# A change to a kernel

A Trainium2 kernel in raw Bass. Each change is traced through the code before it is run; then its result is given, and at the end why.

## The inputs

From the reference program:

~~~python
kernel_name = 'mk_perceiver_d1_seqx_r2_f9faf3'
~~~

The reference program's inputs, by name, type and shape:

~~~text
x: float32 [16, 64, 512]
ctx_1024: float32 [16, 512, 512]
L0_xattn_Wq: float32 [512, 1024]
L0_xattn_bq: float32 [1024]
L0_xattn_Wk: float32 [512, 1024]
L0_xattn_bk: float32 [1024]
L0_xattn_Wv: float32 [512, 1024]
L0_xattn_bv: float32 [1024]
L0_xattn_Wo: float32 [1024, 512]
L0_xattn_bo: float32 [512]
L0_xattn_ln_gamma: float32 [512]
L0_xattn_ln_beta: float32 [512]
L0_attn_Wq: float32 [512, 512]
L0_attn_bq: float32 [512]
L0_attn_Wk: float32 [512, 512]
L0_attn_bk: float32 [512]
L0_attn_Wv: float32 [512, 512]
L0_attn_bv: float32 [512]
L0_attn_Wo: float32 [512, 512]
L0_attn_bo: float32 [512]
L0_ffn_W1: float32 [8, 512, 2048]
L0_ffn_b1: float32 [8, 2048]
L0_ffn_W2: float32 [8, 2048, 512]
L0_ffn_b2: float32 [8, 512]
L0_ffn_Wr: float32 [512, 8]
L0_ffn_br: float32 [8]
~~~

## The kernel

This version passes the check below. Parts that the changes do not touch are left out, as marked.

~~~python
from contextlib import ExitStack
import numpy as np
import concourse.bass as bass
from concourse import mybir
F32 = mybir.dt.float32
F32R = mybir.dt.float32r
BF16 = mybir.dt.bfloat16
U32 = mybir.dt.uint32
I32 = mybir.dt.int32
ALU = mybir.AluOpType
ACT = mybir.ActivationFunctionType
AX = mybir.AxisListType.X
KB = 1024
P = 128
class Stage:
    def __init__(self, sem, step):
        self.sem, self.step, self.count = sem, step, 0
# ... lines 18 to 20 left out
class Program:
# ... lines 22 to 27 left out
    def stage(self, name, step):
        if name not in self.stages:
            self.stages[name] = Stage(self.stack.enter_context(self.nc.semaphore(name)), step)
        return self.stages[name]
    def run(self, engine, stage, waits, emit, step=1):
        if isinstance(stage, tuple):
            assert self.optional is None
            stages = tuple(self.stage(x, step) for x in stage)
            self.lists[engine].append((tuple(w for w in waits if w), emit, stages))
            return tuple(x.ticket() for x in stages)
        s = self.stage(stage, 16 if engine == "sync" else step)
        before = s.count
        t = s.ticket()
        item = (tuple(w for w in waits if w), emit, s)
        if self.optional is None:
            self.lists[engine].append(item)
        else:
            self.optional[1][engine].append(item)
            self.optional[2][engine].setdefault(stage, [s, before, 0])[2] += s.step
        return t
# ... lines 48 to 60 left out
    def emit_all(self, block):
# ... lines 62 to 66 left out
        def items(eng, reached, values, todo):
            for waits, fn, stage in todo:
                if callable(waits):
                    with eng.If(waits(values)):
                        items(eng, dict(reached), values, fn)
                    with eng.Else():
                        for s, before, n in stage:
                            if before:
                                eng.wait_ge(s.sem, before)
                            if s.step == 16:
                                src, dst = self.skip_copies[s]
                                eng.dma_start(dst, src).then_inc(s.sem, n)
# ... lines 79 to 85 left out
                elif isinstance(stage, tuple):
                    for s, ins in zip(stage, fn(eng)):
                        ins.then_inc(s.sem, s.step)
                elif fn is not None:
                    fn(eng).then_inc(stage.sem, stage.step)
# ... lines 91 to 96 left out
def perceiver_block(nc, a, out):
    B, TB, D = 16, 64, 512
    T = B * TB
    NT = T // P
    KD = D // P
# ... lines 102 to 104 left out
    NJ = HV // P
    NKT = NKEY // P
    H2, HD2 = 16, 32
    E, HID = 8, 2048
    NI = HID // P
# ... lines 110 to 112 left out
    with ExitStack() as stack:
        pg = Program(nc, stack)
        run = pg.run
        base = -(-nc.sbuf_base // 64) * 64
        def place(name, kb, shape, dt=F32):
            return nc.alloc_sbuf_tensor_at(name, shape, dt, offset=base + int(kb * KB))
        psum = stack.enter_context(nc.psum_tensor("psum", [P, 8, 512], F32))
        bank = [psum[:, i, :] for i in range(8)]
        small_at = [0]
        def small(name, shape, dt=F32):
            kb = small_at[0]
            n = int(np.prod(shape[1:])) * (2 if dt == BF16 else 4)
            small_at[0] += -(-n // 32) / 32
            assert small_at[0] <= 3
            return place(name, kb, shape, dt)
        ident = small("ident", [P, P])
        b1c = small("b1c", [P, E * NI])
        wT = small("wT", [E, P])
        bqc = small("bqc", [P, NJ])
        bqs = small("bqs", [P, NJ])
        bkc = small("bkc", [P, NJ])
        mv = small("mv", [P, NT, 2])
        rstd = small("rstd", [P, NT])
        nmr = small("nmr", [P, NT])
        bst = small("bst", [P, 4, 6])
        mv2 = small("mv2", [P, 4, 2])
        rstd2 = small("rstd2", [P, 4, 2])
        mhalf = small("mhalf", [P, 2])
        smn, ssum, srec = (small(n, [P, 3]) for n in ("smn", "ssum", "srec"))
        mx2, sm2, rc2 = (small(n, [P, 2, 8]) for n in ("mx2", "sm2", "rc2"))
        wgt = small("wgt", [P, NT, E])
# ... lines 144 to 152 stand in the diff
        ctx = [[place(f"ctx{r}{i}", o + 16 * r + 8 * i, [P, KD, NKEY], F32R) for i in range(2)] for r in range(2)]
        xs = place("xs", o + 16, [P, NT, D])
        xnT = [place(f"xnT{i}", o + 32 + 16 * i, [P, KD, T], F32R) for i in range(2)]
        Wq = [place(f"Wq{i}", o + 64 + 16 * i, [P, KD, HV], F32R) for i in range(2)]
        qbd = [[place(f"qbd{r}{i}", o + 32 + 8 * r + 4 * i, [P, NJ, P], F32R) for i in range(2)] for r in range(2)]
        kT = [[place(f"kT{r}{i}", o + 48 + 4 * r + 2 * i, [P, NKEY], F32R) for i in range(2)] for r in range(2)]
        V = [place(f"V{r}", o + 56 + 8 * r, [P, NKT, 512]) for r in range(3)]
        Pr = [place(f"Pr{r}", o + 80 + 2 * r, [P, NKEY]) for r in range(2)]
        PT = [place(f"PT{r}", o + 84 + 2 * r, [P, NKEY]) for r in range(2)]
        bvb = place("bvb", o + 88, [P, HV])
        Wo = [place(f"Wo{i}", c0 + 64 + 16 * i, [P, NJ, D], F32R) for i in range(2)]
        oT = [[place(f"oT{r}{i}", o + 8 * r + 4 * i, [P, NJ, P], F32R) for i in range(2)] for r in range(2)]
        x1 = place("x1", c0 + 32, [P, NT, D])
        bob = place("bob", c0 + 48, [P, D])
        gab = place("gab", c0 + 50, [P, D])
        beb = place("beb", c0 + 52, [P, D])
        xr = [place(f"xr{r}", c0 + 54 + 2 * r, [P, D]) for r in range(2)]
        ya = [place(f"ya{r}", c0 + 58 + 2 * r, [P, D]) for r in range(2)]
        nxc = place("nxc", c0 + 62, [P, D])
        nxall = place("nxall", c0, [P, 2 * KD, T], F32R)
        Wa = [[place(f"Wa{w}{i}", o + 16 + 16 * w + 8 * i, [P, KD, D], F32R) for i in range(2)] for w in range(4)]
        s0 = c0 + 48
        absb = [place(f"absb{w}", s0 + 2 * w, [P, D]) for w in range(4)]
        cosb = place("cosb", s0 + 8, [P, D])
        sinb = place("sinb", s0 + 10, [P, D])
        nx2 = place("nx2", s0 + 12, [P, D])
        wrp = place("wrp", s0 + 14, [P, KD, P])
        r0 = s0 + 16
        x2c = place("x2c", s0 + 20, [P, KD, P])
        qk = [place(f"qk{w}", s0 + 22 + 2 * w, [P, D]) for w in range(2)]
        rtmp = [place(f"rtmp{w}", s0 + 26 + 2 * w, [P, D]) for w in range(2)]
        vn = [place(f"vn{r}", s0 + 30 + 2 * r, [P, D]) for r in range(2)]
        kT2 = [place(f"kT2{r}", s0 + 34 + 2 * r, [P, KD, P]) for r in range(2)]
        P2 = [place(f"P2{r}", s0 + 38 + 2 * r, [P, 8, TB]) for r in range(2)]
        PT2 = [place(f"PT2{r}", s0 + 42 + 2 * r, [P, D]) for r in range(2)]
        s1 = o
        qbd2 = [place(f"qbd2{r}", s1 + 8 * r, [P, 2, 8, P]) for r in range(2)]
        s2 = o + 80
        Vbd = [place(f"Vbd{r}", s2 + 4 * r, [P, 2, 4, P]) for r in range(2)]
        o2f = place("o2f", s2 + 8, [P, 4, P])
        o2 = [place(f"o2{i}", s2 + 10 + 2 * i, [P, 4, P], F32R) for i in range(2)]
        TW = 256
# ... lines 195 to 201 stand in the diff
        rank = place("rank", r0 + 1, [P, NW, NT * E])
        rowdata = place("rowdata", r0 + 2, [P, NT, E, 6], BF16)
        rank0 = place("rank0", r0 + 2.75, [P, NT * E])
        wrest = place("wrest", r0 + 3, [P, NT, E])
        rowcol = place("rowcol", r0 + 3.25, [P, NT, 6])
        dump = place("dump", r0 + 3.5, [P, NC])
        found = place("found", r0 + 3.5 + 1 / 32, [P, NC, 6])
        rowid = place("rowid", r0 + 3.5 + 3 / 32, [P, 4, NC])
        count = place("count", r0 + 3.5 + 4 / 32, [P, E], I32)
        gidx = [place(f"gidx{r}", r0 + 3.5 + (5 + r) / 32, [P, NC], U32) for r in range(3)]
        sidx = [place(f"sidx{r}", r0 + 3.5 + (8 + r) / 32, [P, NC], U32) for r in range(3)]
# ... lines 213 to 220 stand in the diff
        hs = [[place(f"hs{r}{i}", e0 + 2 + 2 * r + i, [P, TW], F32R) for i in range(2)] for r in range(3)]
        ys = [place(f"ys{r}", e0 + 8 + 2 * r, [P, D]) for r in range(2)]
        onehot = place("onehot", e0 + 12, [P, NT, TW], BF16)
        def dma(stage, dst, src, *waits):
            return run("sync", stage, waits, lambda e: e.dma_start(dst, src))
        def copy_act(stage, dst, src, *waits, **kw):
            return run("scalar", stage, waits, lambda e: e.activation(dst, src, ACT.Copy, **kw))
        def tt(engine, stage, dst, x, y, op, *waits):
            return run(engine, stage, waits, lambda e: e.tensor_tensor(dst, x, y, op))
        def products(stage, dst, pairs, *waits):
            def emit(e):
                for n, (l, r) in enumerate(pairs):
                    mm = e.matmul(dst, l, r, start=n == 0, stop=n == len(pairs) - 1)
                return mm
            return run("tensor", stage, waits, emit)
        def split_pairs(lhs, rhs):
            return [p for (lh, ll), (rh, rl) in zip(lhs, rhs) for p in ((lh, rh), (lh, rl), (ll, rh))]
        def transposes(stage, dst, srcs, *waits):
            def emit(e):
                for n, s in enumerate(srcs):
# ... lines 241 to 257 stand in the diff
            t = run("vector", "ln_small", [*waits, ln_used.get(ring)], lambda e: e.bn_stats(st, src))
            t = run("vector", "ln_small", [t], lambda e: e.bn_aggr(m, st))
            t = run("vector", "ln_small", [t], lambda e: e.tensor_scalar(r[:, 0:1], m[:, 1:2], EPS, None, ALU.add))
            return tt("gpsimd", "ln_pow", r[:, 0:1], r[:, 0:1], mhalf[:, 0:1], ALU.pow, t, t_mhalf)
        ln_used = {}
# ... lines 263 to 269 stand in the diff
        t_mhalf = run("gpsimd", "mhalf", [], lambda e: e.memset(mhalf[:], -0.5))
        t_ident = dma("const_ident", ident[:], a["ident"])
        x_got = [dma(f"x_loaded{h}", xs[:, 2 * h:2 * h + 2, :], x_in[:, 2 * h:2 * h + 2, :]) for h in range(4)]
        for dst, name in ((bqc, "bq"), (bkc, "bk"), (b1c, "b1")):
            t_cols = dma("const_columns", dst[:], a[name])
        t_bqs = run("vector", "bq_scaled", [t_cols], lambda e: e.tensor_scalar(bqs[:], bqc[:], SCALE1, None, ALU.mult))
        t_wq = [load_split(a["Wq"][k * P:(k + 1) * P, :], Wq[0][:, k, :], Wq[1][:, k, :], "vector" if k % 2 else "gpsimd") for k in range(KD)]
        def load_ctx(b, *waits):
# ... lines 278 to 282 left out
        def x_stats(h):
# ... lines 284 to 286 left out
            s = slice(2 * h, 2 * h + 2)
# ... lines 288 to 296 left out
        def x_turn(t):
            tr = transposes("xnT_psum", bank[t % 2], [xs[:, t, k * P:(k + 1) * P] for k in range(KD)],
                            xn_done[t], t_ident, bank_read.get(t % 2))
            src = bank[t % 2].rearrange("p (k q) -> p k q", k=KD)
            dst = [x[:, :, t * P:(t + 1) * P] for x in xnT]
            hi = copy_act("xnT_hi", dst[0], src, tr)
            bank_read[t % 2] = xnT_done[t] = tt("vector", "xnT_lo", dst[1], src, dst[0], ALU.subtract, hi)
        q_evac = [None, None]
        def project_q(half, j):
# ... lines 306 to 308 left out
            ps = products("q_psum", bank[2 + n % 2],
# ... lines 310 to 322 left out
        for w, src in (("v", "Wv"), ("k", "Wk")):
# ... lines 324 to 345 left out
        NS = B * NJ
# ... lines 347 to 378 left out
        def project_k(n):
# ... lines 380 to 386 left out
            hi = run("scalar", "k_hi", [ps, t_cols, s_done.get(n - 2), a_done], lambda e: e.activation(
# ... lines 388 to 444 left out
        k_last, v_last = kp_done[NS - 1], vp_done[NS - 1]
        b_done = pv_done[NS - 1]
        for dst, name in ((bob, "bo"), (gab, "gamma"), (beb, "beta")):
            t_cvec = dma("const_c", dst[:], a[name].partition_broadcast(P), k_last)
        t_wa = []
        def load_wa(n):
            w, c = divmod(n, 2)
            src = a[("aWq", "aWk", "aWv", "aWo")[w]].rearrange("(k p) n -> p k n", p=P)
            cs = slice(2 * c, 2 * c + 2)
            t_wa.append(load_split(src[:, cs, :], Wa[w][0][:, cs, :], Wa[w][1][:, cs, :], "gpsimd", b_done, k_last))
        oT_done, oT_read, c_read, ya_read, ya_pre, x1_pre, x1_done = {}, {}, {}, {}, {}, {}, {}
        xr_got, c_psum, nxc_read, nx_done = {}, {}, {}, {}
        ctx0_free = [kp_done[NS - NJ - 1], vp_done[NS - NJ - 1]]
        def c_split(t):
            r, ts = t % 2, slice(t * P, (t + 1) * P)
            hi = copy_act("oT_hi", oT[r][0][:], QO[:, :, ts], o_done[2 * NJ * (t + 1) - 1], oT_read.get(t - 2), *ctx0_free)
            oT_done[t] = tt("vector", "oT_lo", oT[r][1][:], QO[:, :, ts], oT[r][0][:], ALU.subtract, hi)
# ... lines 462 to 469 stand in the diff
            r = t % 2
            c_psum[t] = products("c_psum", bank[r], split_pairs([pair(oT[r], slice(None), j) for j in range(NJ)],
                                                               [pair(Wo, slice(None), j) for j in range(NJ)]),
                                 oT_done[t], *t_wo, c_read.get(t - 2), k_free[r])
            oT_read[t] = c_psum[t]
        ya_stat, x1_stat = {}, {}
        def c_sum(t):
            r = t % 2
            c_read[t] = tt("vector", "c_sum", ya[r][:], bank[r], ya[r][:], ALU.add, ya_pre[t], c_psum[t])
# ... lines 479 to 488 stand in the diff
            n = ln_apply("nx_done", x1[:, t, :], nxc[:], 2 + r, x1_stat[t], nxc_read.get(t - 1))
# ... lines 490 to 497 stand in the diff
            if t + 1 < NT:
                c_split(t + 1)
            if t < NT:
                c_product(t)
                load_wa(t)
            if 0 <= t - 2 < NT:
# ... lines 504 to 509 stand in the diff
                c_sum(t)
        c_done = [x1_done[NT - 1], c_psum[NT - 1], nxc_read[NT - 1], nx_done[NT - 1]]
        c_end = [x1_done[NT - 1], c_psum[NT - 1], nxc_read[NT - 1]]
        for w in range(4):
            t_d = dma("const_d", absb[w][:], a[("abq", "abk", "abv", "abo")[w]].partition_broadcast(P), *c_end)
        t_d = dma("const_d", cosb[:], a["cos"], *c_end)
        t_d = dma("const_d", sinb[:], a["sin"], *c_end)
        for r in range(2):
            t_z2 = run("gpsimd", "d_zero", c_end, lambda e, r=r: e.memset(qbd2[r][:], 0.0))
        for r in range(2):
            t_z2 = run("gpsimd", "d_zero", c_end + [b_done], lambda e, r=r: e.memset(Vbd[r][:], 0.0))
        t_zw = run("gpsimd", "d_zero", c_end, lambda e: e.memset(wrp[:], 0.0))
        t_e = dma("const_e", brb[:], a["br"].partition_broadcast(P))
        t_e = dma("const_e", wrp[:, :, 0:E], a["Wr"].rearrange("(k p) e -> p k e", p=P), t_zw)
        t_e = dma("const_e", b2s[:], a["b2"], b_done)
        for dst, name in ((iota, "iota"), (before, "before"), (ones, "ones"), (rowcol, "rowcol"), (dump, "dump")):
            t_e = dma("const_e", dst[:], a[name], *c_end)
        free = {i: list(c_done) for i in range(8)}
        qkv_psum, rope_done, v2_ready, vbd_ready, qb_ready, kt2_ready, qk_read = {}, {}, {}, {}, {}, {}, {}
        s2_psum, p2_ready, p2_read, pt2_ready, o2_psum, o2_ready, o2_read, x2_done = {}, {}, {}, {}, {}, {}, {}, {}
        o2f_read = {}
        acc = x1
        def qkv_pairs(t, w):
            ts = slice(t * P, (t + 1) * P)
# ... lines 534 to 537 left out
        def d_products(w, t, ts):
            big = qkv_pairs(t, w) if t is not None else []
            narrow = score_pairs(ts, w) if ts is not None else []
            def emit(e):
                last = [None, None]
# ... lines 543 to 550 left out
            if big:
                waits += [nx_done[t], *t_wa[2 * w:2 * w + 2], *free[w]]
            if narrow:
                waits += [qb_ready[ts], kt2_ready[ts], *free[5 + w]]
            got = dict(zip(stages, run("tensor", tuple(stages), waits, emit)))
            if big:
                qkv_psum[t, w] = got["qkv_psum"]
            if narrow:
                s2_psum[ts, w] = got["s2_psum"]
        def wide(v):
            return v.unsqueeze(2).to_broadcast([P, 8, TB])
        def d_softmax_a(t, b2):
            sv = bank[5 + b2].rearrange("p (j k) -> p j k", j=8)
            m = mx2[:, b2, :]
            x = run("vector", "s2_max", [s2_psum[t, b2]], lambda e: e.tensor_reduce(m, sv, AX, ALU.max))
            x = tt("vector", "s2_shift", P2[b2][:], sv, wide(m), ALU.subtract, x, p2_read.get(b2))
            free[5 + b2] = [x]
            p2_ready[t, b2] = run("scalar", "s2_exp", [x], lambda e: e.activation(P2[b2][:], P2[b2][:], ACT.Exp, scale=SCALE2))
        def d_softmax_b(t, b2):
            s, rc = sm2[:, b2, :], rc2[:, b2, :]
# ... lines 571 to 576 stand in the diff
            xe, te, se = (v.rearrange("p (c two) -> p c two", two=2) for v in (qk[w][:], rtmp[w][:], sinb[:]))
            tt("vector", "rope_sin", te[:, :, 0], xe[:, :, 1], se[:, :, 0], ALU.mult, x, rope_done.get(w))
            m = tt("vector", "rope_sin", te[:, :, 1], xe[:, :, 0], se[:, :, 1], ALU.mult, x, rope_done.get(w))
            rope_done[w] = tt("gpsimd", "rope_cos", qk[w][:], qk[w][:], cosb[:], ALU.mult, m)
        def d_rope(w):
            rope_done[w] = tt("vector", "rope_done", qk[w][:], qk[w][:], rtmp[w][:], ALU.add, rope_done[w])
        def d_v(t):
            r = t % 2
            v = tt("vector", "v2_done", vn[r][:], bank[2], absb[2][:], ALU.add, qkv_psum[t, 2], t_d, vbd_ready.get(t - 2))
            free[2] = [v]
            for b2 in range(2):
                for j2 in range(2):
                    vbd_ready[t] = dma(f"vbd_loaded{r}", Vbd[r][64 * j2:64 * j2 + 64, b2, :, 64 * j2:64 * j2 + 64],
                                       vn[r][64 * b2:64 * b2 + 64, :].rearrange("p (j z) -> p j z", j=4)[:, :, 64 * j2:64 * j2 + 64],
                                       v, t_z2, o2_psum.get((t - 2, 1)))
        def d_turn(t):
            r = t % 2
            for w in range(2):
                tr = transposes("qkT_psum", bank[3 + w], [qk[w][:, g * P:(g + 1) * P] for g in range(4)], rope_done[w], *free[3 + w])
                qk_read[w] = tr
                if w == 0:
                    src = bank[3].rearrange("p (g b q) -> p b g q", g=4, b=2)
                    for h in range(4):
                        rs = slice(32 * h, 32 * h + 32)
                        dst = qbd2[r][rs, :, h // 2:8:2, 64 * (h % 2):64 * (h % 2) + 64]
# ... lines 602 to 606 left out
        def d_turn_p(t, b2):
# ... lines 608 to 610 left out
            free[3 + b2] = [pt2_ready[t, b2]]
        def d_weigh(t):
            for b2 in range(2):
                def emit(e, b2=b2):
                    for g in range(4):
                        mm = e.matmul(bank[1 + b2][:, g * P:(g + 1) * P], Vbd[t % 2][:, b2, g, :], PT2[b2][:, g * P:(g + 1) * P], start=True, stop=True)
                    return mm
                o2_psum[t, b2] = run("tensor", "o2_psum", [pt2_ready[t, b2], vbd_ready[t], *free[1 + b2]], emit)
            both = psum[:, 1:3, :].rearrange("p b (g h q) -> p b g h q", g=4, h=2)
            for h in range(4):
                rs = slice(32 * h, 32 * h + 32)
                c = copy_act("o2_copy", o2f[rs, :, :].rearrange("p g (b q) -> p b g q", b=2), both[rs, :, :, h % 2, :], o2_psum[t, 1], o2f_read.get(t - 1))
            free[1], free[2] = [c], [c]
            hi = copy_act("o2_hi", o2[0][:], o2f[:], c, o2_read.get(t - 1))
            o2_ready[t] = o2f_read[t] = tt("vector", "o2_lo", o2[1][:], o2f[:], o2[0][:], ALU.subtract, hi)
        def d_out(t):
            ps = products("d_psum", bank[0], split_pairs([pair(o2, slice(None), g) for g in range(4)],
# ... lines 628 to 650 stand in the diff
            ex_done = run("scalar", "route_exp", [x], lambda e: e.activation(ex, lg, ACT.Exp, bias=ng[:, 0:1]))
            m = run("vector", "route", [x], lambda e: e.tensor_scalar(mk, lg, top[:, 1:2], None, ALU.is_ge))
            m = run("vector", "route", [m], lambda e: e.tensor_copy(maskb[:, t, :], mk))
            x = tt("vector", "route", ex, ex, mk, ALU.mult, ex_done, m)
# ... lines 655 to 742 stand in the diff
        xgT_read, xgT_ready, idx_ready, gathered, xg_read, ys_stored, scattered = {}, {}, {}, {}, {}, {}, [None]
        onehot_ready, onehot_read = [None], [None]
        state = {"h": 0, "g_last": {}, "hs_last": {}, "hs_read": {}}
        def buffer_of(e, k):
            return e % 2 if k == 0 else 2
        def find_a(e_, k):
            for t in range(NT):
                col = t * E + e_
                x = run("vector", "onehot", [t_rank, onehot_read[0], *(d_done if onehot_read[0] is None else [])],
                        lambda e, t=t, col=col: e.tensor_scalar(onehot[:, t, :], iota[:], rank[:, k, col:col + 1], None, ALU.is_equal))
            onehot_ready[0] = x
        def find_b(e_, k):
            r = buffer_of(e_, k)
            def emit(e):
                for c in range(NC):
                    for t in range(NT):
                        mm = e.matmul(bank[5][:, 8 * c:8 * c + 6], onehot[:, t, c * P:(c + 1) * P], rowdata[:, t, e_, :],
                                      start=t == 0, stop=t == NT - 1)
                return mm
            ps = run("tensor", "found_psum", [onehot_ready[0], t_rowdata, *found_free[0]], emit)
            onehot_read[0] = ps
            x = run("vector", "found", [ps], lambda e: e.tensor_copy(found[:], bank[5][:, 0:8 * NC].rearrange("p (c z) -> p c z", c=NC)[:, :, 0:6]))
            found_free[0] = [x]
            f = lambda z: found[:, :, z]
            old = [gathered.get(r), scattered[0]]
            row = run("vector", "found", [x], lambda e: e.scalar_tensor_tensor(rowid[:, 0, :], f(0), float(P), f(1), ALU.mult, ALU.add))
            w = tt("vector", "found", rowid[:, 1, :], f(2), f(3), ALU.add, x)
            u = tt("vector", "found", rowid[:, 2, :], f(5), dump[:], ALU.mult, x)
            g = run("vector", "found", [row, *old], lambda e: e.tensor_copy(gidx[r][:], rowid[:, 0, :]))
            v = tt("vector", "found", rowid[:, 3, :], rowid[:, 0, :], dump[:], ALU.add, row)
            w = tt("vector", "found", gw[r][:], rowid[:, 1, :], f(4), ALU.add, w, *ys_stored.values())
# ... lines 774 to 787 stand in the diff
                lo = tt("vector", "xgT_lo", dst[1], src, dst[0], ALU.subtract, hi)
                xt_free[c] = [lo]
            xgT_ready[e_, k] = lo
        def up(e_, k, i):
            r = buffer_of(e_, k)
            n = state["h"]
            state["h"] += 1
            bk = bank[n % 3]
            ps = products("h_psum", bk[:, 0:TW], split_pairs([(Wh[i][0][:, q * P:(q + 1) * P], Wh[i][1][:, q * P:(q + 1) * P]) for q in range(KD)],
                                                            [pair(xgT[r], slice(None), q) for q in range(KD)]),
                          w_slot[e_, i], xgT_ready[e_, k], *h_free[n % 3])
            xgT_read[r] = ps
            col = e_ * NI + i
            g = run("scalar", "gelu", [ps, state["g_last"].get(n % 2), t_cols, *(d_done if n < 2 else [])],
                    lambda e: e.activation(gl[n % 2][:], bk[:, 0:TW], ACT.Gelu, bias=b1c[:, col:col + 1]))
            h_free[n % 3] = [g]
            hi = run("vector", "h_hi", [g, state["hs_read"].get(n % 3), *(d_done if n < 3 else [])],
# ... lines 805 to 808 left out
        def down(e_, k, i, n):
            r = buffer_of(e_, k)
            hr = hs[n % 3]
            def emit(e):
                for c in range(NC):
                    for m, (x, y) in enumerate(((0, 0), (0, 1), (1, 0))):
                        mm = e.matmul(bank[3 + c][:], hr[x][:, c * P:(c + 1) * P], Wh[i][y][:, 512:1024],
                                      start=i == 0 and m == 0, stop=i == NI - 1 and m == 2)
                return mm
            ps = run("tensor", "y_psum", [state["hs_last"][n % 3], *(sum(y_free.values(), []) if i == 0 else [])], emit)
            state["hs_read"][n % 3] = ps
            slot_read[e_, i] = ps
            if i == NI - 1:
                last = scattered[0]
                for c in range(NC):
                    s = run("scalar", "y_done", [ps, idx_ready[e_, k], ys_stored.get(c), *(d_done if e_ == 0 else [])],
                            lambda e, c=c: e.activation(ys[c][:], bank[3 + c][:], ACT.Copy, scale=gw[r][:, c:c + 1]))
                    y_free[c] = [s]
                    scattered[0] = run("gpsimd", "out_added", [s, last, out_seeded[0]], lambda e, c=c: e.indirect_dma_start(
                        out, bass.IndirectOffsetOnAxis(sidx[r][:, c:c + 1], 0), ys[c][:], None, compute_op=ALU.add), step=16)
                for c in range(NC):
                    ys_stored[c] = scattered[0]
        def expert_tile(e_, k, between):
            ns = {}
            for i in range(NI + 1):
                if i < NI:
                    ns[i] = up(e_, k, i)
                if i >= 1:
                    down(e_, k, i - 1, ns[i - 1])
                    if k == 0 and e_ + 1 < E:
# ... lines 839 to 854 stand in the diff
            pg.load_value("rows", ("tensor", "vector", "scalar", "gpsimd"), count[0:1, e_:e_ + 1], T, t_count)
            pg.begin_optional(lambda v: v["rows"] > TW)
            expert_tile(e_, 1, {})
            pg.end_optional()
            pg.begin_optional(lambda v: v["rows"] > 2 * TW)
            for k in range(2, NW):
                find_a(e_, k)
                find_b(e_, k)
                find_c(e_, k)
                expert_tile(e_, k, {})
            pg.end_optional()
            if e_ + 1 < E:
                n_ = e_ + 1
                expert_tile(e_, 0, {1: [lambda: find_a(n_, 0)], 3: [lambda: find_b(n_, 0)], 6: [lambda: find_c(n_, 0)],
                                    8: [lambda: find_a(n_, 1)], 10: [lambda: find_b(n_, 1)], 13: [lambda: find_c(n_, 1)]})
            else:
                expert_tile(e_, 0, {})
# ... lines 872 to 887 left out
def routing_tables():
    bf16 = mybir.dt.np(BF16)
    rowcol = np.zeros((128, 8, 6), np.float32)
# ... lines 891 to 900 left out
def kernel(**inputs):
# ... lines 902 to 904 left out
    E, D, HID = g["L0_ffn_W1"].shape
# ... lines 906 to 930 left out
~~~

## The check

Each version is built for the chip and then run in the instruction-level simulator with its race detector on. The run must end, and the outputs must be finite and agree with the reference within bounds. A version can fail by a data race, a semaphore race, a deadlock, NaN or inf, wrong values, a read of memory that it has not written, or a refusal by the build. The simulator fills memory that was never written with NaN and refuses most reads of bytes that still belong to an earlier tile.

## Change 1, to the kernel above

~~~diff
--- before.py
+++ after.py
@@ -144,9 +144,10 @@
         brb = small("brb", [P, E])
         rt = small("rt", [P, 6, E])
         maskb = small("maskb", [P, NT, E], BF16)
+        maskc = small("maskc", [P, NT, E], BF16)
         c0 = 3
         QO = place("QO", c0, [P, NJ, T])
-        raw = [place(f"raw{i}", c0 + 96 + 4 * i, [P, 1024]) for i in range(3)]
+        raw = [place(f"raw{i}", c0 + (96 if i < 3 else 20) + 4 * i, [P, 1024]) for i in range(6)]
         Wk = [place(f"Wk{i}", c0 + 32 + 16 * i, [P, KD, HV], F32R) for i in range(2)]
         Wv = [place(f"Wv{i}", c0 + 64 + 16 * i, [P, KD, HV], F32R) for i in range(2)]
         o = c0 + 108
@@ -195,7 +196,7 @@
         NC = TW // P
         NW = T // TW
         xgT = [[place(f"xgT{r}{i}", c0 + 8 * r + 4 * i, [P, KD, TW], F32R) for i in range(2)] for r in range(3)]
-        xg = [place(f"xg{r}", c0 + 24 + 2 * r, [P, D]) for r in range(2)]
+        xg = [place(f"xg{r}", c0 + (24 if r < 2 else 40) + 2 * r, [P, D]) for r in range(4)]
         iota = place("iota", r0, [P, TW], BF16)
         before = place("before", r0 + 0.5, [P, P], BF16)
         ones = place("ones", r0 + 0.75, [P, P], BF16)
@@ -213,8 +214,9 @@
         gw = [place(f"gw{r}", r0 + 3.5 + (11 + r) / 32, [P, NC]) for r in range(3)]
         x2n_dram = nc.dram_tensor("x2n_rows", (T, D), F32).ap()
         b2s = place("b2s", s2 + 14, [E, D])
-        slots = [(kb, kb + 4) for kb in ([o + 16 + 8 * i for i in range(8)] + [o, o + 8] + [s0, s0 + 8] + [s0 + 20 + 8 * i for i in range(3)])]
+        slots = [(kb, kb + 4) for kb in ([o + 16 + 8 * i for i in range(6)] + [o, o + 8, s0, s0 + 28, s0 + 36])]
         slots.append((s0 + 44, c0 + 28))
+        slots += [(kb, kb + 4) for kb in (o + 64, o + 72, s0 + 8, s0 + 20)]
         Wh = [[place(f"Wh{n}{i}", kb[i], [P, 1024], F32R) for i in range(2)] for n, kb in enumerate(slots)]
         e0 = o + 80
         gl = [place(f"gl{r}", e0 + r, [P, TW]) for r in range(2)]
@@ -241,17 +243,17 @@
                     mm = e.transpose(dst[:, n * P:(n + 1) * P], s, ident[:])
                 return mm
             return run("tensor", stage, waits, emit)
-        raw_used = [None] * 3
-        raw_n = [0]
+        raw_used = [None] * 6
+        ring = {"next": 0, "size": 3}
         def load_split(src, hi, lo, lo_engine, *waits):
-            n = raw_n[0]
-            raw_n[0] += 1
-            r = raw[n % 3]
+            n = ring["next"]
+            ring["next"] = (n + 1) % ring["size"]
+            r = raw[n]
             shaped = r[:] if len(src.shape) == 2 else r[:].rearrange("p (a b) -> p a b", a=src.shape[1])
-            got = dma(f"raw_loaded{n % 3}", shaped, src, raw_used[n % 3])
+            got = dma(f"raw_loaded{n}", shaped, src, raw_used[n])
             h = copy_act("split_hi", hi, shaped, got, *waits)
             t = tt(lo_engine, f"split_lo_{lo_engine}", lo, shaped, hi, ALU.subtract, h)
-            raw_used[n % 3] = t
+            raw_used[n] = t
             return t
         def ln_stats(src, ring, *waits):
             st, m, r = bst[:, ring, :], mv2[:, ring, :], rstd2[:, ring, :]
@@ -263,7 +265,7 @@
         def ln_apply(stage, src, dst, ring, *waits):
             m, r = mv2[:, ring, :], rstd2[:, ring, :]
             t = run("vector", "ln_small", waits, lambda e: e.scalar_tensor_tensor(r[:, 1:2], m[:, 0:1], -1.0, r[:, 0:1], ALU.mult, ALU.mult))
-            t = run("vector", stage, [t], lambda e: e.tensor_scalar(dst, src, r[:, 0:1], r[:, 1:2], ALU.mult, ALU.add))
+            t = run("scalar", stage, [t], lambda e: e.activation(dst, src, ACT.Identity, bias=r[:, 1:2], scale=r[:, 0:1]))
             ln_used[ring] = t
             return t
         x_in = a["x"].rearrange("(t p) d -> p t d", p=P)
@@ -462,8 +464,8 @@
         def c_before(t):
             r = t % 2
             xr_got[t] = dma(f"xr_loaded{r}", xr[r][:], x_in[:, t, :], k_last, ya_pre.get(t - 2), x1_pre.get(t - 2))
-            x = run("vector", "c_res", [xr_got[t], ya_read.get(t - 2), k_last], lambda e: e.tensor_scalar(
-                ya[r][:], xr[r][:], rstd[:, t:t + 1], nmr[:, t:t + 1], ALU.mult, ALU.add))
+            x = run("scalar", "c_res", [xr_got[t], ya_read.get(t - 2), k_last], lambda e: e.activation(
+                ya[r][:], xr[r][:], ACT.Identity, bias=nmr[:, t:t + 1], scale=rstd[:, t:t + 1]))
             ya_pre[t] = tt("gpsimd", "c_bias", ya[r][:], ya[r][:], bob[:], ALU.add, x, t_cvec)
             x1_pre[t] = tt("gpsimd", "c_beta", x1[:, t, :], xr[r][:], beb[:], ALU.add, xr_got[t], t_cvec)
         def c_product(t):
@@ -479,10 +481,10 @@
             ya_stat[t] = ln_stats(ya[r][:], r, c_read[t])
         def c_scale(t):
             r = t % 2
-            y = run("vector", "c_norm", [ya_stat[t]], lambda e: e.tensor_scalar(ya[r][:], ya[r][:], mv2[:, r, 0:1], rstd2[:, r, 0:1], ALU.subtract, ALU.mult))
-            ln_used[r] = y
-            y = tt("vector", "c_norm", ya[r][:], ya[r][:], gab[:], ALU.mult, y)
-            x1_done[t] = ya_read[t] = tt("vector", "x1_done", x1[:, t, :], ya[r][:], x1[:, t, :], ALU.add, y, x1_pre[t])
+            y = run("vector", "c_norm", [c_read[t], ya_stat[t]], lambda e: e.scalar_tensor_tensor(
+                ya[r][:], ya[r][:], mv2[:, r, 0:1], gab[:], ALU.subtract, ALU.mult))
+            x1_done[t] = ya_read[t] = ln_used[r] = run("vector", "x1_done", [y, x1_pre[t]], lambda e: e.scalar_tensor_tensor(
+                x1[:, t, :], ya[r][:], rstd2[:, r, 0:1], x1[:, t, :], ALU.mult, ALU.add))
             x1_stat[t] = ln_stats(x1[:, t, :], 2 + r, x1_done[t])
         def c_normal(t):
             r, ts = t % 2, slice(t * P, (t + 1) * P)
@@ -490,8 +492,11 @@
             tr = transposes("nxT_psum", bank[2 + r], [nxc[:, k * P:(k + 1) * P] for k in range(KD)], n, nx_done.get(t - 2), v_free[r])
             nxc_read[t] = tr
             src = bank[2 + r].rearrange("p (k q) -> p k q", k=KD)
-            hi = copy_act("nxT_hi", nxall[:, 0:KD, ts], src, tr, oT_done[t])
-            nx_done[t] = tt("vector", "nxT_lo", nxall[:, KD:2 * KD, ts], src, nxall[:, 0:KD, ts], ALU.subtract, hi)
+            nx_hi[t] = copy_act("nxT_hi", nxall[:, 0:KD, ts], src, tr, oT_done[t])
+        nx_hi = {}
+        def c_normal_lo(t):
+            src, ts = bank[2 + t % 2].rearrange("p (k q) -> p k q", k=KD), slice(t * P, (t + 1) * P)
+            nx_done[t] = tt("vector", "nxT_lo", nxall[:, KD:2 * KD, ts], src, nxall[:, 0:KD, ts], ALU.subtract, nx_hi[t])
         c_split(0)
         c_before(0)
         for t in range(NT + 3):
@@ -504,6 +509,8 @@
                 c_normal(t - 2)
             if 0 <= t - 1 < NT:
                 c_scale(t - 1)
+            if 0 <= t - 2 < NT:
+                c_normal_lo(t - 2)
             if t + 1 < NT:
                 c_before(t + 1)
             if t < NT:
@@ -571,6 +578,7 @@
             x = run("vector", "s2_sum", [p2_ready[t, b2]], lambda e: e.tensor_reduce(s, P2[b2][:], AX, ALU.add))
             x = run("vector", "s2_sum", [x], lambda e: e.reciprocal(rc, s))
             p2_ready[t, b2] = tt("vector", "p2_done", P2[b2][:], P2[b2][:], wide(rc), ALU.mult, x)
+        x1_bias = {}
         def d_bias(t, w):
             x = tt("vector", "qk_done", qk[w][:], bank[w], absb[w][:], ALU.add, qkv_psum[t, w], t_d, qk_read.get(w))
             free[w] = [x]
@@ -628,23 +636,26 @@
                                                         [pair(Wa[3], slice(None), g) for g in range(4)]),
                           o2_ready[t], *t_wa[6:8], *free[0])
             o2_read[t] = ps
-            xb = tt("gpsimd", "x1_bias", x1[:, t, :], x1[:, t, :], absb[3][:], ALU.add, *c_done, t_d)
-            x2_done[t] = tt("vector", "x2_done", x1[:, t, :], bank[0], x1[:, t, :], ALU.add, ps, xb)
+            x2_done[t] = tt("vector", "x2_done", x1[:, t, :], bank[0], x1[:, t, :], ALU.add, ps, x1_bias[t])
             free[0] = [x2_done[t]]
             x2_stat[t] = ln_stats(x1[:, t, :], t % 2, x2_done[t])
         x2_stat, x2n_stored, x2T_psum, x2T_ready, lg_psum, wgt_done, acc_mm, out_seeded = {}, {}, {}, {}, {}, {}, {}, [None]
         def d_normal(t):
             n = ln_apply("e_norm", x1[:, t, :], nx2[:], t % 2, x2_stat[t], x2T_psum.get(t - 1), x2n_stored.get(t - 1))
             x2n_stored[t] = dma("x2n_stored", x2n_dram[t * P:(t + 1) * P, :], nx2[:], n)
-            tr = transposes("x2T_psum", bank[7], [nx2[:, k * P:(k + 1) * P] for k in range(KD)], n, *free[7])
+            x2n_done[t] = n
+        x2n_done = {}
+        def d_turn_x2(t):
+            tr = transposes("x2T_psum", bank[7], [nx2[:, k * P:(k + 1) * P] for k in range(KD)], x2n_done[t], *free[7])
             x2T_psum[t] = tr
             x2T_ready[t] = copy_act("x2T_done", x2c[:], bank[7].rearrange("p (k q) -> p k q", k=KD), tr, lg_psum.get(t - 1))
             free[7] = [x2T_ready[t]]
-        def route(t):
+        def logits(t):
             ps = products("lg_psum", bank[7][:, 0:P], [(x2c[:, k, :], wrp[:, k, :]) for k in range(KD)], x2T_ready[t], t_e, *free[7])
             lg_psum[t] = ps
+        def route(t):
             lg, top, ex, mk, sm, ng = (rt[:, i, :] for i in range(6))
-            x = tt("vector", "route", lg, bank[7][:, 0:E], brb[:], ALU.add, ps, t_e, wgt_done.get(t - 1))
+            x = tt("vector", "route", lg, bank[7][:, 0:E], brb[:], ALU.add, lg_psum[t], t_e, wgt_done.get(t - 1))
             free[7] = [x]
             x = run("vector", "route", [x], lambda e: e.max(top, lg))
             x = run("vector", "route", [x], lambda e: e.tensor_scalar(ng[:, 0:1], top[:, 0:1], -1.0, None, ALU.mult))
@@ -655,88 +666,124 @@
             x = run("vector", "route", [x], lambda e: e.tensor_reduce(sm[:, 0:1], ex, AX, ALU.add))
             x = run("vector", "route", [x], lambda e: e.reciprocal(sm[:, 1:2], sm[:, 0:1]))
             wgt_done[t] = run("vector", "route", [x], lambda e: e.tensor_scalar(wgt[:, t, :], ex, sm[:, 1:2], None, ALU.mult))
+        def route_data(t):
+            if t + 1 < NT:
+                seen[t + 1] = (tt("vector", "seen", maskc[:, t + 1, :], maskc[:, t, :], maskb[:, t, :], ALU.add, wgt_done[t], seen[t]))
+            x = wgt_done[t]
+            rest = wgt
+            for k in range(3):
+                part = rowdata[:, t, :, 2 + k]
+                x = run("vector", "rowdata", [x, rowdata0], lambda e, rest=rest, part=part: e.tensor_copy(part, rest[:, t, :]))
+                if k < 2:
+                    x = tt("vector", "rowdata", wrest[:, t, :], rest[:, t, :], part, ALU.subtract, x)
+                    rest = wrest
+            rowdata_done[t] = x
+        rowdata_done = {}
+        rowdata0 = run("gpsimd", "rowdata0", [t_e], lambda e: e.tensor_copy(rowdata[:], rowcol[:].unsqueeze(2).to_broadcast([P, NT, E, 6])))
+        seen = {0: run("gpsimd", "rowdata0", [], lambda e: e.memset(maskc[:, 0, :], 0.0))}
+        def seed_turn(t):
+            tr = run("tensor", "wT_psum", [wgt_done[t], *free[7]], lambda e: e.transpose(bank[7][0:E, 0:P], wgt[:, t, :], ident[:]))
+            wT_ready[t] = copy_act("wT_done", wT[:], bank[7][0:E, 0:P], tr, acc_mm.get(t - 1))
+        wT_ready = {}
         def seed(t):
-            tr = run("tensor", "wT_psum", [wgt_done[t], *free[7]], lambda e: e.transpose(bank[7][0:E, 0:P], wgt[:, t, :], ident[:]))
-            c = copy_act("wT_done", wT[:], bank[7][0:E, 0:P], tr, acc_mm.get(t - 1))
-            ps = products("seed_psum", bank[7], [(wT[:], b2s[:])], c, t_e)
+            ps = products("seed_psum", bank[7], [(wT[:], b2s[:])], wT_ready[t], t_e)
             acc_mm[t] = ps
             s = tt("vector", "acc_done", acc[:, t, :], bank[7], acc[:, t, :], ALU.add, ps, wgt_done[t])
             free[7] = [s]
             out_seeded[0] = dma("out_seeded", out[t * P:(t + 1) * P, :], acc[:, t, :], s)
             if t < NC:
                 out_seeded[0] = dma("out_seeded", out[T + t * P:T + (t + 1) * P, :], acc[:, t, :], s)
-        wa_free = {}
         w12 = a["W12"]
         w_slot, slot_read = {}, {}
+        def slot_left(i):
+            last = NT - 1
+            if i < 6:
+                return [qkv_psum[last, i // 2]]
+            if i < 8:
+                return [s2_psum[last, 1]]
+            if i == 8:
+                return [x1_bias[last], rope_done[0], rope_done[1], vbd_ready[last]]
+            if i == 9:
+                return [rope_done[1], vbd_ready[last], s2_psum[last, 1]]
+            if i < 12:
+                return [p2_read[0], p2_read[1], o2_psum[last, 1], qkv_psum[last, 2]]
+            if i < 14:
+                return [o2_read[last]]
+            return [lg_psum[last], x2T_psum[last], x2n_stored[last], rope_done[0], rope_done[1], qk_read[0], qk_read[1]]
         def load_w(e, i):
             w_slot[e, i] = load_split(w12[e, i], Wh[i][0][:], Wh[i][1][:], "vector" if i % 3 == 2 else "gpsimd",
-                                      *((wa_free[i // 2] if i < 6 else d_done) if e == 0 else [slot_read[e - 1, i]]))
-        for i in range(NT + 4):
+                                      *(slot_left(i) if e == 0 else [slot_read[e - 1, i]]))
+        def load_ahead(n):
+            if i >= NT:
+                for _ in range(n):
+                    load_w(0, len(w_slot))
+        for i in range(NT + 3):
             on = lambda k: 0 <= i - k < NT
             t, ts = (i if on(0) else None), (i - 1 if on(1) else None)
             for w in range(3):
                 if on(0) or (on(1) and w < 2):
                     d_products(w, t, ts if w < 2 else None)
+                if on(3) and w == 0:
+                    d_turn_x2(i - 3)
+                if on(3) and w == 1:
+                    logits(i - 3)
             if on(0):
                 d_bias(t, 0)
             if on(1):
                 d_softmax_a(i - 1, 0)
             if on(0):
                 d_rope(0)
+            load_ahead(1)
             if on(1):
                 d_softmax_b(i - 1, 0)
             if on(0):
                 d_bias(t, 1)
             if on(1):
                 d_softmax_a(i - 1, 1)
+            if on(3):
+                route(i - 3)
             if on(0):
                 d_rope(1)
+            load_ahead(1)
             if on(1):
                 d_softmax_b(i - 1, 1)
             if on(0):
                 d_v(t)
+                x1_bias[t] = tt("gpsimd", "x1_bias", x1[:, t, :], x1[:, t, :], absb[3][:], ALU.add, *c_done, t_d)
             if on(2):
                 d_out(i - 2)
             if on(1):
                 d_turn_p(i - 1, 0)
                 d_turn_p(i - 1, 1)
             if on(3):
-                route(i - 3)
-                seed(i - 3)
+                seed_turn(i - 3)
             if on(0):
                 d_turn(t)
+            load_ahead(1)
             if on(1):
                 d_weigh(i - 1)
+            if on(3):
+                seed(i - 3)
+                route_data(i - 3)
             if on(2):
                 d_normal(i - 2)
-            if i >= NT:
-                for w in range(3):
-                    wa_free[w] = [qkv_psum[NT - 1, w]]
-                for n in range(2) if i < NT + 3 else ():
-                    load_w(0, 2 * (i - NT) + n)
+            load_ahead(1)
         d_done = [out_seeded[0], o2_read[NT - 1], x2T_psum[NT - 1], o2_psum[NT - 1, 1], wgt_done[NT - 1], o2_ready[NT - 1],
-                  x2T_ready[NT - 1], acc_mm[NT - 1], *free[7], lg_psum[NT - 1], x2n_stored[NT - 1], t_z2]
+                  rowdata_done[NT - 1], x2T_ready[NT - 1], acc_mm[NT - 1], *free[7], lg_psum[NT - 1], x2n_stored[NT - 1], t_z2]
         def emit_rank(e):
             for t in range(NT):
-                for u in range(t + 1):
-                    e.matmul(bank[7][:, t * E:(t + 1) * E], (before if u == t else ones)[:], maskb[:, u, :], start=u == 0, stop=u == t)
-            for u in range(NT):
-                mm = e.matmul(bank[7][:, NT * E:(NT + 1) * E], ones[:], maskb[:, u, :], start=u == 0, stop=u == NT - 1)
+                e.matmul(bank[7][:, t * E:(t + 1) * E], before[:], maskb[:, t, :], start=True, stop=False)
+                e.matmul(bank[7][:, t * E:(t + 1) * E], ones[:], maskc[:, t, :], start=False, stop=True)
+            for n, m in enumerate((maskb, maskc)):
+                mm = e.matmul(bank[7][:, NT * E:(NT + 1) * E], ones[:], m[:, NT - 1, :], start=n == 0, stop=n == 1)
             return mm
-        rk = run("tensor", "rank_psum", [wgt_done[NT - 1], t_e, *free[7]], emit_rank)
+        rk = run("tensor", "rank_psum", [wgt_done[NT - 1], seen[NT - 1], t_e, *free[7]], emit_rank)
         flat_mask = maskb[:].rearrange("p t e -> p (t e)")
         x = run("vector", "rank_done", [rk], lambda e: e.scalar_tensor_tensor(rank0[:], bank[7][:, 0:NT * E], 1.0, flat_mask, ALU.add, ALU.mult))
         t_count = run("vector", "rank_done", [rk], lambda e: e.tensor_copy(count[:], bank[7][:, NT * E:(NT + 1) * E]))
         for k in range(NW):
             t_rank = run("vector", "rank_done", [x], lambda e, k=k: e.tensor_scalar(rank[:, k, :], rank0[:], -1.0 - k * TW, None, ALU.add))
-        x = run("vector", "rowdata", [t_e], lambda e: e.tensor_copy(rowdata[:], rowcol[:].unsqueeze(2).to_broadcast([P, NT, E, 6])))
-        rest = wgt
-        for k in range(3):
-            x = run("vector", "rowdata", [x, *wgt_done.values()], lambda e, k=k, rest=rest: e.tensor_copy(rowdata[:, :, :, 2 + k], rest[:]))
-            if k < 2:
-                x = tt("vector", "rowdata", wrest[:], rest[:], rowdata[:, :, :, 2 + k], ALU.subtract, x)
-                rest = wrest
-        t_rowdata = x
+        t_rowdata = rowdata_done[NT - 1]
         h_free = {i: [*d_done, t_rank, t_count] for i in range(3)}
         y_free = {c: list(d_done) for c in range(NC)}
         found_free, xt_free = [list(d_done)], {c: list(d_done) for c in range(NC)}
@@ -774,14 +821,16 @@
             v = tt("vector", "found", sidx[r][:], rowid[:, 3, :], rowid[:, 2, :], ALU.subtract, v, u, *old)
             idx_ready[e_, k] = v
             for c in range(NC):
-                gathered[r] = run("gpsimd", "gathered", [g, *x2n_stored.values(), xg_read.get(c)],
-                                  lambda e, c=c: e.indirect_dma_start(xg[c][:], None, x2n_dram, bass.IndirectOffsetOnAxis(gidx[r][:, c:c + 1], 0)), step=16)
+                b = 2 * (k % 2) + c
+                gathered[r] = run("gpsimd", f"gathered{k % 2}", [g, *x2n_stored.values(), xg_read.get(b), out_seeded[0]],
+                                  lambda e, c=c, b=b: e.indirect_dma_start(xg[b][:], None, x2n_dram, bass.IndirectOffsetOnAxis(gidx[r][:, c:c + 1], 0)), step=16)
             gathered[e_, k] = gathered[r]
         def find_c(e_, k):
             r = buffer_of(e_, k)
             for c in range(NC):
-                tr = transposes("xgT_psum", bank[6 + c], [xg[c][:, q * P:(q + 1) * P] for q in range(KD)], gathered[e_, k], *xt_free[c])
-                xg_read[c] = tr
+                b = 2 * (k % 2) + c
+                tr = transposes("xgT_psum", bank[6 + c], [xg[b][:, q * P:(q + 1) * P] for q in range(KD)], gathered[e_, k], *xt_free[c])
+                xg_read[b] = tr
                 src = bank[6 + c][:].rearrange("p (k q) -> p k q", k=KD)
                 dst = [z[:, :, c * P:(c + 1) * P] for z in xgT[r]]
                 hi = copy_act("xgT_hi", dst[0], src, tr, xgT_read.get(r), *(d_done if e_ == 0 else []))
@@ -839,16 +888,19 @@
                         load_w(e_ + 1, i - 1)
                 for fn in between.get(i, ()):
                     fn()
+        ring["size"] = len(raw)
+        raw_used[3:] = [out_seeded[0]] * 3
+        find_a(0, 1)
+        find_b(0, 1)
         find_a(0, 0)
         find_b(0, 0)
-        find_a(0, 1)
+        find_c(0, 1)
+        load_w(0, len(w_slot))
         find_c(0, 0)
-        find_b(0, 1)
-        find_c(0, 1)
-        for i in range(6, NI):
-            load_w(0, i)
-        skipped = nc.dram_tensor("skipped", (2, P, 8), F32).ap()
-        for n, name in enumerate(("gathered", "out_added")):
+        while len(w_slot) < NI:
+            load_w(0, len(w_slot))
+        skipped = nc.dram_tensor("skipped", (3, P, 8), F32).ap()
+        for n, name in enumerate(("gathered0", "gathered1", "out_added")):
             pg.skip_copies[pg.stage(name, 16)] = (ident[:, 0:8], skipped[n])
         pg.close("gpsimd", [t_ident])
         for e_ in range(E):
~~~

### Trace

1. The hunks, in order.
- `maskc` joins the small area; `raw` grows to six, with 3..5 at c0+32, 36 and 40.
- `xg` grows to four, with 2 and 3 at c0+44 and c0+46.
- `slots` is reordered.
- `load_split` uses a ring of size 3, later 6.
- `ln_apply` and `c_res` move to the scalar engine.
- `c_scale` fuses four ops into two.
- `nxT_lo` is split off as `c_normal_lo`.
- `x1_bias` moves earlier; `d_normal` and `route` are split up.
- `rowdata` and the mask prefix `seen` are built per tile.
- `slot_left` and `load_ahead` replace `wa_free`; the loop is NT+3 trips.
- `emit_rank` is shortened.
- Gathers use `gathered0` and `gathered1`, with four `xg` buffers; `skipped` gets three rows.

2. Small area, in bytes. KD is 4, and the 16 KB `Wq` gives HV=1024, so NJ=8. ident, b1c and wT take 1536. bqc, bqs and bkc take 96 (1632). mv 64, rstd 32, nmr 32 (1760). bst 96, mv2 32, rstd2 32, mhalf 32 (1952). The three softmax smalls take 96 (2048). mx2, sm2 and rc2 take 192 (2240). wgt 256, brb 32, rt 192, maskb 128 (2848). With maskc's 128 the total is 2976, against 3072 in `assert small_at[0] <= 3`.

3. raw[3..5] covers c0+32..44 and xg[2..3] covers c0+44..48. Together that is exactly x1, which is also acc. Could a load land before acc is stored? `raw_used[3:] = [out_seeded[0]] * 3` and the gather's extra `out_seeded[0]` carry the final count of that semaphore, so every store has landed. The e_norm read of x1, now on scalar, precedes acc_done through x2T, logits and wgt_done. Ring size stays 3 until after the D loop, so raw[3] is not used earlier.

4. Slots, sixteen for NI=16. `load_ahead` runs four times in each of trips 8, 9 and 10, giving slots 0..11; 12..15 follow the loop.
- 0..5 are Wa[0..2], one 8 KB half each; `qkv_psum[last, i // 2]` is the last reader.
- 6 and 7 are qbd2; s2_psum[7,1] is emitted in trip 8, the loads in trip 9.
- 8 is absb[0..3]: x1_bias, both rope tickets and vbd_ready[7] cover it.
- 9 is s0+28..36: rtmp[1], vn[0], vn[1], kT2[0]. Does anything cover vn[0], read by the tile 6 DMAs on another semaphore, vbd_loaded0? o2_psum of tile 6 waits `vbd_ready[t]`, and s2_psum[7,1] follows it on TensorE. The Trainium skill's TensorE page has matmuls complete in program order, so that wait reaches back.
- 10 is kT2[1], P2 and PT2[0]; p2_read and o2_psum[7,1] cover them.
- 11 is PT2[1] plus c0+28..32, the last plane of nxall; o2_psum and qkv_psum[7,2] cover both.
- 12 and 13 are Wa[3], read by o2_read[7].
- 14 is cosb, sinb, nx2 and wrp; 15 is x2c, qk and rtmp[0]. The final tuple lists the rope, lg_psum, x2T_psum, x2n_stored and qk_read tickets.

5. Can load_ahead deadlock the sync or scalar queue? Each ticket it waits for is already emitted: the latest of the `slot_left` tickets, o2_psum[7,1], comes in trip 8 while slot 10 loads in trip 10. Waits that point only backwards in emission order cannot form a cycle.

6. `ln_apply`: activation takes Identity with `[P,1]` bias and scale, which ScalarE accepts as pointer operands. It waits only for vector `t`. That op carries the stats ticket and the dst-free tickets, so the gpsimd pow and nxc or nx2 reuse are ordered through it. The next overwrite of mv2 or rstd2 waits `ln_used.get(ring)`, now the scalar ticket.

7. `c_res` on scalar writes ya[r] after `ya_read.get(t - 2)`. The xr reload waits ya_pre(t-2), which waits this op. rstd and nmr come from phase A, whose writer lines are left out; k_last stays as a wait.

8. `c_scale`: (ya-mean)*gab, then *rstd+x1, is the former arithmetic. The wait on ya_stat covers mv2 and rstd2; gab arrives through `t_cvec` in c_bias, then c_sum. ln_used[r] is now x1_done, the last reader of rstd2.

9. `c_normal_lo(t)` waits nx_hi[t], which waited oT_done[t], so QO's columns of tile t are free. Bank 2+r is retransposed only after nx_done(t-2), emitted two trips earlier. At t=9 the loop still emits tile 7, so nx_done[7] exists.

10. x1_bias in trip t waits all of c_done. nxc_read[7] implies every scalar read of x1 in phase C; x2_done then waits x1_bias[t]. That order holds.

11. Bank 7 in one trip: x2T waits the last acc_done; logits wait x2T_ready; route's add waits lg_psum; wT_psum waits that add through free[7]; seed_psum waits wT_ready; acc_done ends. nx2 for tile t is turned in trip t+3 before d_normal(t+1), which waits x2T_psum[t]. Trip 10 handles tile 7, so NT+3 trips suffice. wT reuse waits acc_mm(t-1), and x2c reuse waits lg_psum(t-1).

12. rowdata0 waits t_e, whose const_e DMAs waited c_end, so the Wo bytes beneath are dead. The parts split as before: bf16 of wgt, then of the remainder, twice. Each step waits the prior x, and t is a function argument, so no late binding occurs. t_rowdata is tile 7's ticket on one vector semaphore, which includes the earlier tiles.

13. Masks: maskc[t] is the sum of maskb[0..t-1], at most 7, exact in bf16. `before` on maskb[t] plus `ones` on maskc[t] equals the old chain; the total is maskb[7]+maskc[7]. maskc[0] is memset before its first read. Groups in bank 7 run one after another, so clearing bits with start hurts none of them. The rank matmuls wait seen[7].

14. Gathers: b is 0,1 for k=0 or 2 and 2,3 for k=1 or 3. Two DMAs share each semaphore, but the ticket waited for is the second's, a full total. Can k=2 and the next k=0 mix on gathered0? The latter waits `xg_read.get(b)`, set by transposes that waited the former. With k=1 issued before k=0 the two counts are separate. gidx[2] reuse waits gathered[2].

15. Skip path: gathered0, gathered1 and out_added each have a skipped row, and `skipped` has three. Repeat writes wait `before`, the previous total. After a skip, gathered[2] is gathered1's total, waited before the next k=1 gather is issued.

16. found and rowid are shared by find_b(0,1) and find_b(0,0), all on the vector queue; the second's found copy waits found_psum, whose matmuls waited an onehot ticket issued after the first's vector ops, while the gathers read their own gidx[r].

17. No fault emerges. The riskiest new access is slot 9 over vn[0], closed by `vbd_ready[t]` in d_weigh followed in TensorE order by s2_psum[7,1]. Next is raw[3..5] over acc, closed by `raw_used[3:] = [out_seeded[0]] * 3`. What remains is the left-out lines, such as phase A's use of the helpers. The forecast is a pass.

Verdict before the run: it passes the check (chance of passing: 86 in 100).

### Result

The version passed the check.

## Why change 1 passed

A near version failed with a semaphore race:

~~~text
SemaphoreRace: PE (I-7566) waits for semaphore $207 gathered >= 32, which can be met by Pool (I-30238) (incremented it to 16), Pool (I-30241) (incremented it to 32) and also by Pool (I-30245) (incremented it to 48), Pool (I-30248) (incremented it to 64): on hardware the wait may pass after either.
~~~

From that version to this one:

~~~diff
--- before.py
+++ after.py
@@ -823,5 +823,5 @@
             for c in range(NC):
                 b = 2 * (k % 2) + c
-                gathered[r] = run("gpsimd", "gathered", [g, *x2n_stored.values(), xg_read.get(b), out_seeded[0]],
+                gathered[r] = run("gpsimd", f"gathered{k % 2}", [g, *x2n_stored.values(), xg_read.get(b), out_seeded[0]],
                                   lambda e, c=c, b=b: e.indirect_dma_start(xg[b][:], None, x2n_dram, bass.IndirectOffsetOnAxis(gidx[r][:, c:c + 1], 0)), step=16)
             gathered[e_, k] = gathered[r]
@@ -900,6 +900,6 @@
         while len(w_slot) < NI:
             load_w(0, len(w_slot))
-        skipped = nc.dram_tensor("skipped", (2, P, 8), F32).ap()
-        for n, name in enumerate(("gathered", "out_added")):
+        skipped = nc.dram_tensor("skipped", (3, P, 8), F32).ap()
+        for n, name in enumerate(("gathered0", "gathered1", "out_added")):
             pg.skip_copies[pg.stage(name, 16)] = (ident[:, 0:8], skipped[n])
         pg.close("gpsimd", [t_ident])
~~~

The easiest break was in the gathers. With four `xg` buffers, `b = 2 * (k % 2) + c` gives k=0 and k=1 different buffers. So `xg_read.get(b)` no longer holds one pair of gathers back until the other pair is transposed, and `find_b(0, 1)` and `find_b(0, 0)` both issue before `find_c(0, 1)`.

The near version counted both pairs on one `gathered` semaphore. PE (I-7566) waits for 32, meant to be reached by I-30238 and I-30241. I-30245 and I-30248 could be in flight too and help fill the count. I-7566 is likely the transpose of `find_c(0, 1)`.

The rule is in the message, and the Trainium skill's DMA page states it as well: with two DMAs in flight on one semaphore, a wait that counts only the earlier can pass before the earlier has landed.

`f"gathered{k % 2}"` gives each pair its own count. k=0 and k=2 still share `gathered0`, but they also share buffers, so `xg_read.get(b)` makes the later gather wait for transposes that already waited out the earlier count. Within a pair, the wait is for the second ticket, the full 32. The extra `skipped` row serves the added stage.

The earlier passing kernel shared one `gathered` safely because `xg_read.get(c)` covered both pairs' buffers.

On a chip. No chip run of this version is shown, and a pass in the simulator leaves that open.

The trace in hindsight. The forecast was right. Step 14 decided it: it asked whether gathers on one semaphore can mix, and closed the k=0 and k=2 case with `xg_read.get(b)`, adding that the k=1 and k=0 counts "are separate". The near run confirms that this separation is needed.

One count in the trace is wrong, without bearing on the verdict: step 1 says that `c_scale` fuses four ops into two, but the old code issues three instructions there before `ln_stats`, two on `c_norm` and one on `x1_done`. Recounted: 2976 of 3072 bytes in step 2, sixteen slots and twelve early loads in step 4, c0+32..48 in step 3.

Step 17 names slot 9 over `vn[0]` as the riskiest access; the near run points at the gather semaphore instead. Step 7 rested on left-out phase A lines for `rstd` and `nmr`. The pass settles, for the simulator, the doubts on slot reuse and `raw[3..5]` over `acc`; for the skip path it covers only the branches that the drawn inputs take.

To carry over. When a buffer is multiplied so that two DMA groups can be in flight at once, check whether the old buffer-reuse wait was also what kept their shared semaphore count unambiguous; if so, each group that is waited for separately needs its own semaphore, unless the other group's increments are ordered after the wait or after the increments that the wait counts.
